# A change to a kernel

A Trainium2 kernel in raw Bass. Each change is traced through the code before it is run; then its result is given, and at the end why.

## The inputs

From the reference program:

~~~python
kernel_name = 'mk_flamingo_gated_d1_seqx_r4_3d1d4a'
~~~

The reference program's inputs, by name, type and shape:

~~~text
x: float32 [8, 512, 256]
ctx_1024: float32 [8, 512, 256]
g_xattn: float32 [1]
g_ffn: float32 [1]
L0_xattn_w_q: float32 [256, 256]
L0_xattn_b_q: float32 [256]
L0_xattn_w_k: float32 [256, 256]
L0_xattn_b_k: float32 [256]
L0_xattn_w_v: float32 [256, 256]
L0_xattn_b_v: float32 [256]
L0_xattn_w_o: float32 [256, 256]
L0_xattn_b_o: float32 [256]
L0_ffn_gate_w: float32 [8, 256]
L0_ffn_expert_w: float32 [8, 256, 256]
~~~

## The kernel

This version passes the check below. Parts that the changes do not touch are left out, as marked.

~~~python
from contextlib import ExitStack
import concourse.bass as bass
from concourse import mybir
ALU = mybir.AluOpType
ACT = mybir.ActivationFunctionType
F32 = mybir.dt.float32
F32R = mybir.dt.float32r
BF16 = mybir.dt.bfloat16
I32 = mybir.dt.int32
U32 = mybir.dt.uint32
AX_X = mybir.AxisListType.X
P = 128
EPS = 1e-5
NEG = -1e30
def bank_uses(short, pairs, banks):
    use, at = [], 0
# ... lines 17 to 20 left out
    last = {u: n for n, u in enumerate(use)}
    before = [last[u - banks] if u >= banks else last[at + u - banks] - len(use) for u in use]
    assert at % banks == 0
    return [u % banks for u in use], before
def attention_moe_kernel(nc, x, ctx, g_xattn, g_ffn, w_q, b_q, w_k, b_k, w_v, b_v, w_o, b_o,
                         gate_w, expert_w, out):
    B, T, D = x.shape
    E = gate_w.shape[0]
    HD = 16
    KD = D // P
    TT = T // P
    NT = B * TT
    PAIRS = P // (2 * HD)
    KB = 64
    NKB = T // KB
    TILES = KD * NKB * PAIRS
    BLOCKS = KD * NKB
    BANKS = 4
# ... lines 39 to 49 stand in the diff
    GC = P // TT
    ROUTE_STEPS = 6
    ROUTED = STEPS * SLOTS
    KEY_BLOCKS = 0, 7, 1, 6, 2, 5, 3, 4
    SHORT = [T - KB * kb <= T // 2 for _ in range(KD) for kb in KEY_BLOCKS]
    BANK_OF, READ_BEFORE = bank_uses(SHORT, PAIRS, BANKS)
    AT_CTX = 0, 1
    AT_PROJ = (7, 9), (12, 15), (33, 36), (43, 46)
    AT_XHAT = 28, 24
# ... lines 59 to 61 left out
    AT_GATE, AT_LOGITS, AT_RANK = 37, 43, 51
    AT_ATTN = 43, 11
    AT_X_STATS = 8, 13, 15, 19
# ... lines 65 to 71 stand in the diff
    PROJ = ("k", 0), ("k", 1), ("q", 0), ("q", 1)
    def queries(kb):
        return T - KB * kb
# ... lines 75 to 80 left out
    with ExitStack() as es:
# ... lines 82 to 84 left out
        def sb(name, shape, dt=F32):
            return es.enter_context(nc.sbuf_tensor(name, shape, dt))
        def sem(name):
            return es.enter_context(nc.semaphore(name))
        x_ring = sb("x_ring", [P, 4 * TT, D])
        ctx_in = sb("ctx_in", [P, TT, D])
        xhat = sb("xhat", [P, TT, D])
        ctxT = sb("ctxT", [P, KD, T])
        xhatT = sb("xhatT", [P, KD, T])
        split = sb("split", [P, 4, 2, T], F32R)
        kstack = [sb(f"kstack{h}", [P, PAIRS, 2, T], F32R) for h in range(KD)]
        qstack = [sb(f"qstack{h}", [P, PAIRS, T], F32R) for h in range(KD)]
        v_rows = sb("v_rows", [P, 2, NKB, 2 * PAIRS, 2 * HD])
# ... lines 98 to 103 left out
        wq = sb("wq", [P, KD, D])
        wk = sb("wk", [P, KD, D])
        wv = sb("wv", [P, KD, D])
        wo = sb("wo", [P, KD, D])
        bq = sb("bq", [P, KD])
        bk = sb("bk", [P, KD])
        bv_all = sb("bv_all", [P, 2, D])
        bo_all = sb("bo_all", [P, D])
        gates_in = sb("gates_in", [P, 2])
        gates = sb("gates", [P, 2])
        identity = sb("identity", [P, P])
# ... lines 115 to 117 left out
        stats = sb("stats", [P, TT, 6])
# ... lines 119 to 124 left out
        gate_rows = sb("gate_rows", [E, D])
        gateT = sb("gateT", [P, KD, GC])
        expert_rows = split[:].rearrange("p j h t -> p (j h t)").bitcast(F32).rearrange(
            "p (e d) -> p e d", d=D)
        expertT = sb("expertT", [P, KD, E, D])
# ... lines 130 to 135 stand in the diff
        top_rank = sb("top_rank", [P, TT])
        onehot = sb("onehot", [P, TT, E], BF16)
# ... lines 138 to 146 left out
        padding = sb("padding", [P, ROW])
# ... lines 148 to 163 left out
        pad_row = sb("pad_row", [1, E], I32)
        rows_in = sb("rows_in", [P, SLOTS, ROW])
        v_flat = v_rows[:].rearrange("p a k g d -> p (a k g d)")
        h_rows = v_flat[:, 0:SLOTS * D].rearrange("p (s d) -> p s d", d=D)
        hT = v_flat[:, SLOTS * D:(SLOTS + 4) * D].rearrange("p (s k t) -> p s k t", s=4, k=KD)
        scores_ps = es.enter_context(nc.psum_tensor("scores_ps", [P, BANKS, T], F32))
        attn_ps = es.enter_context(nc.psum_tensor("attn_ps", [P, KD, T], F32))
# ... lines 171 to 183 stand in the diff
        ln_stats = sem("ln_stats")
        ln_mean_var = sem("ln_mean_var")
# ... lines 186 to 192 left out
        xhatT_filled = [sem(f"xhatT_filled{k}") for k in range(KD)]
        xhatT_copied = [sem(f"xhatT_copied{k}") for k in range(KD)]
# ... lines 195 to 201 stand in the diff
        scores_done = sem("scores_done")
        half_scored = [sem(f"half_scored{h}") for h in range(KD)]
# ... lines 204 to 211 left out
        expertT_filled = sem("expertT_filled")
        expertT_copied = sem("expertT_copied")
# ... lines 214 to 219 stand in the diff
        x1_stats = sem("x1_stats")
        x1_mean_var = sem("x1_mean_var")
        x1_var_eps = sem("x1_var_eps")
        x1_rstd = sem("x1_rstd")
# ... lines 224 to 233 left out
        regions_stored = sem("regions_stored")
        padding_ready = sem("padding_ready")
        padding_stored = sem("padding_stored")
        counts_filled = sem("counts_filled")
# ... lines 238 to 249 stand in the diff
        out_rows = out.rearrange("b t d -> (b t) d")
        y_banks = attn_ps[:, 1], misc_ps[:, 0]
        hT_banks = [scores_ps[:, i, 0:D] for i in range(4)]
        expert_banks = [attn_ps[:, 0, 0:D], attn_ps[:, 1, 0:D], misc_ps[:, 0, 0:D], misc_ps[:, 1, 0:D]]
        block = es.enter_context(nc.Block())
        @block.sync
        def _(sp):
            def on_all(v):
                return v.rearrange("(a n) -> a n", a=1).partition_broadcast(P)
            def load_x(c):
                sp.dma_start(x_ring[:, bass.ds(TT * (c % 4), TT), :],
                             x_t[bass.ds(c, 1)].rearrange("a p t d -> (a p) t d")).then_inc(x_loaded, 16)
            def load_ctx(c):
                sp.dma_start(ctx_in[:], ctx_t[bass.ds(c, 1)].rearrange("a p t d -> (a p) t d"))\
                    .then_inc(ctx_loaded, 16)
            def store_split(c, j):
# ... lines 266 to 312 stand in the diff
                    load_ctx(b + 2)
# ... lines 314 to 333 stand in the diff
            sp.wait_ge(regions_stored, 16 * NT + 16)
            sp.wait_ge(plan_ready, 2)
            def load_tile(i, s, first):
                at = sp.value_load(tile_row[0:1, bass.ds(SLOTS * i + s, 1)], min_val=0,
                                   max_val=E * REGION)
                if not first:
                    sp.wait_ge(row_stored[s], 16 * i)
                sp.dma_start(rows_in[:, s, :], regions[bass.ds(at, P), :]).then_inc(tile_loaded[s], 16)
# ... lines 342 to 346 left out
            for s in range(SLOTS):
                sp.wait_ge(row_stored[s], 16 * STEPS)
        @block.gpsimd
        def _(pool):
# ... lines 351 to 358 left out
            for rows, base, done in ((P, KB, consts_zeroed), (KB, 0, consts_ready)):
# ... lines 360 to 362 left out
                last.then_inc(done, 1)
                pool.wait_ge(done, 2 if rows == P else 1)
# ... lines 365 to 380 left out
            nc.gpsimd.iota(padding[:, ID:ID + 1].bitcast(U32), pattern=[[0, 1]], base=B * T,
                           channel_multiplier=1).then_inc(padding_ready, 1)
            nc.gpsimd.affine_select(out=upto[:], in_=upto[:], compare_op=ALU.is_ge, fill=0.0, base=0,
                                    pattern=[[1, E], [-1, E]], channel_multiplier=0)
# ... lines 385 to 392 stand in the diff
            def x_row(c, t):
                return x_ring[:, bass.ds(TT * (c % 4) + t, 1), :].rearrange("p a d -> p (a d)")
            def centre(c, ts):
                if 0 in ts:
                    for k in range(KD):
                        pool.wait_ge(xhatT_filled[k], c)
# ... lines 399 to 419 left out
            def x1_rstd_of(c):
                pool.wait_ge(x1_var_eps, c + 1)
                nc.gpsimd.tensor_tensor(x1_rows[:, :, RSTD], x1_eps[:], minus_half[:], ALU.pow)\
                    .then_inc(x1_rstd, 1)
            def scatter(c, t):
                if t == 0:
# ... lines 426 to 431 stand in the diff
            def scale_v(b, blk):
                if blk < 0:
# ... lines 434 to 444 left out
                nc.gpsimd.tensor_tensor(v_scaled[:, slot], rows,
                                        z_inv[:, slot, :].unsqueeze(2).to_broadcast([P, PAIRS, 2 * HD]),
                                        ALU.mult).then_inc(v_scaled_done, 1)
            def iteration(b, first=False, ln=True):
                for blk in range(BLOCKS):
# ... lines 450 to 460 left out
                        if blk in (9, 11):
                            normalise_x(b + 2, range(blk - 9, blk - 7))
# ... lines 463 to 473 stand in the diff
                iteration(b)
# ... lines 475 to 479 left out
            for t in range(TT):
# ... lines 481 to 487 stand in the diff
                    .then_inc(row_stored[s], 16)
            last_id = nc.gpsimd.to_reg(B * T - 1)
            with pool.Fori(1, STEPS + 1) as count:
                for s in range(SLOTS):
                    store_tile(count, s)
        @block.tensor
        def _(pe):
# ... lines 495 to 499 left out
            def transpose_ctx(c, k):
                if k == 0:
                    pe.wait_ge(ctx_loaded, 16 * (c + 1))
                    if not (isinstance(c, int) and c < 2):
                        pe.wait_ge(seen_ready, c - 1)
                    elif c == 1:
                        pe.wait_ge(proj_lo[3], c)
                transposes(misc_ps[:, k], ctx_in, k).then_inc(ctxT_filled[k], 1)
            def transpose_xhat(c, k):
                pe.wait_ge(xhat_ready, c + 1)
                if k == 1 or isinstance(c, int) and c < 2:
                    pe.wait_ge(proj_lo[k], c + 1)
                else:
                    pe.wait_ge(y_added[1], c - 1)
                transposes(misc_ps[:, k], xhat, k).then_inc(xhatT_filled[k], 1)
            def project(c, j, k):
                a, m = PROJ[j]
                src, w = (ctxT, wk) if a == "k" else (xhatT, wq)
                if k == 0:
                    for i in range(KD):
                        pe.wait_ge(ctxT_copied[i] if a == "k" else xhatT_copied[i], c + 1)
                    if j == 3:
                        pe.wait_ge(proj_lo[2], c + 1)
                half = nc.tensor.matmul(misc_ps[:, PROJ_BANK[j], :], w[:, k, P * m:P * (m + 1)], src[:, k, :],
                                        start=(k == 0), stop=(k == KD - 1))
                if k == KD - 1:
                    half.then_inc(proj_filled[j], 1)
            def project_v(c, i, t):
                if t == 0:
                    if i == 1:
                        pe.wait_ge(v_copied[0], c + 1)
                    elif not (isinstance(c, int) and c == 0):
                        pe.wait_ge(attn_copied[0], c)
                cols = slice(P * (2 * i + t), P * (2 * i + t + 1))
                for k in range(KD):
                    last = nc.tensor.matmul(attn_ps[:, 0, D * t:D * (t + 1)], ctxT[:, k, cols],
                                            wv[:, k, :], start=(k == 0), stop=(k == KD - 1))
                if t == 1:
                    last.then_inc(v_filled[i], 1)
            def project_out(c, i, t, bank_free=None, count=0):
                if t == 0:
# ... lines 541 to 543 left out
                    else:
                        pe.wait_ge(bank_free, count)
# ... lines 546 to 553 left out
            def transpose_x1(c, k, bank_free=None, count=0):
                for i in range(2):
                    pe.wait_ge(y_added[i], c + 1)
                if k == 1 and bank_free is not None:
                    pe.wait_ge(bank_free, count)
# ... lines 559 to 634 left out
            def prepare(c, n):
                for k in range(KD):
                    if n == AT_CTX[k]:
                        transpose_ctx(c, k)
                    if n == AT_XHAT[k]:
                        transpose_xhat(c, k)
                    for j in range(4):
                        if n == AT_PROJ[j][k]:
                            project(c, j, k)
                for i in range(2):
                    for t in range(2):
                        if n == AT_V[i][t]:
                            project_v(c, i, t)
# ... lines 648 to 671 left out
            def iteration(b, first=False, prep=True):
                for n in range(TILES):
# ... lines 674 to 681 left out
                    elif n in AT_EXPERT:
                        e = AT_EXPERT.index(n)
                        if e == 0:
                            pe.wait_ge(experts_in, 32)
                            pe.wait_ge(xhatT_copied[1], B)
                        elif e == 1:
                            pe.wait_ge(y_added[1], B - 1)
                        elif e == 5:
                            pe.wait_ge(logits_read, B - 1)
                        else:
# ... lines 692 to 709 stand in the diff
                iteration(b)
# ... lines 711 to 717 left out
            transpose_x1(B - 1, 1, expertT_copied, E)
# ... lines 719 to 721 left out
            pe.wait_ge(seen_ready, B + 1)
# ... lines 723 to 736 stand in the diff
                    pe.wait_ge(expert_read[s + 4], i)
                for k in range(KD):
# ... lines 739 to 753 stand in the diff
                step(i)
# ... lines 755 to 768 stand in the diff
            def split_hi(c, j):
# ... lines 770 to 776 stand in the diff
            def copy_attn(b, h):
                act.wait_ge(pv_done, BLOCKS * b + NKB * (h + 1))
                nc.scalar.copy(attnT[:, h, :], attn_ps[:, h, :]).then_inc(attn_copied[h], 1)
            def exps(b, n, first):
                blk, g = divmod(n, PAIRS)
                slot = blk % RING
                act.wait_ge(max_done, TILES * b + n + 1)
# ... lines 784 to 786 left out
                nc.scalar.activation(probs[:, slot, g, 0:L], score_columns(n, L), ACT.Exp,
                                     bias=neg_max[:, slot, g:g + 1],
                                     accum_out=z_sum[:, slot, g:g + 1]).then_inc(exp_done, 1)
            def prepare(c, n):
                if n == AT_CTX[0]:
                    if not (isinstance(c, int) and c == 0):
                        act.wait_ge(v_filled[1], c)
                    copy(ctxT[:, 0, :], misc_ps[:, 0, :], ctxT_filled[0], c + 1, ctxT_copied[0])
                if n == AT_XHAT[0]:
                    if not (isinstance(c, int) and c == 0):
                        act.wait_ge(proj_filled[3], c)
                    copy(xhatT[:, 0, :], misc_ps[:, 0, :], xhatT_filled[0], c + 1, xhatT_copied[0])
                for j in range(4):
                    if n == AT_PROJ[j][1]:
                        split_hi(c, j)
            def copy_x1T(c, k):
                copy(x1T[:, k, :], (attn_ps[:, 1, :], misc_ps[:, 1, :])[k], x1T_filled[k], c + 1,
# ... lines 804 to 820 stand in the diff
                        copy_x1T(b - 1, AT_X1T.index(n))
                    if n == AT_GATE and not first:
                        copy_logits(b - 1)
# ... lines 824 to 831 stand in the diff
            iteration(B - 1, last=True)
            copy_attn(B - 1, 1)
# ... lines 834 to 864 stand in the diff
                nc.vector.scalar_tensor_tensor(
                    split_order(split[:, j, 1, :], j), natural(misc_ps[:, PROJ_BANK[j], :]),
                    (bk if a == "k" else bq)[:, m:m + 1],
                    split_order(split[:, j, 0, :], j).bitcast(F32), ALU.add, ALU.subtract).then_inc(proj_lo[j], 1)
            def copy_v(c, i, s):
                if s == 0:
                    dve.wait_ge(v_filled[i], c + 1)
                for head in range(2):
                    dst = v_rows[64 * head:64 * (head + 1), bass.ds(c % 2, 1),
                                 4 * i + s:4 * i + s + 3:2, :, HD * head:HD * (head + 1)]
                    src = attn_ps[64 * s:64 * (s + 1), 0, :].rearrange(
                        "p (t g s d) -> p s t g d", t=2, s=2, d=HD)[:, head]
                    bias = bv_all[64 * s:64 * (s + 1)].rearrange(
                        "p t (g s d) -> p s t g d", s=2, d=HD)[:, head]
                    last = nc.vector.tensor_tensor(dst.rearrange("p a t g d -> p (a t) g d"), src,
                                                   bias, ALU.add)
                if s == 1:
                    last.then_inc(v_copied[i], 1)
            def add_y(b, i):
                dve.wait_ge(y_filled[i], b + 1)
                if i == 0:
                    dve.wait_ge(resid_ready, b + 1)
                    dve.wait_ge(regions_stored, 16 * TT * b + 16)
# ... lines 888 to 893 left out
            def finish(c, n):
# ... lines 895 to 921 left out
                if n == AT_LOGITS:
                    dve.wait_ge(logits_filled, c + 1)
                    nc.vector.reduce_max(best[:], logits, AX_X).then_inc(route, 1)
                if n == AT_LOGITS + 1:
# ... lines 926 to 929 left out
                    nc.vector.tensor_tensor(ranked[:], ranked[:], first_wins[:], ALU.mult)\
                        .then_inc(route, 1)
                if n == AT_LOGITS + 2:
                    after(c, 2)
                    nc.vector.reduce_max(top_rank[:], ranked[:], AX_X).then_inc(route, 1)
                if n == AT_LOGITS + 3:
# ... lines 936 to 941 stand in the diff
                        .then_inc(rank_read, 1)
                    with nc.allow_low_precision(reason="counts up to NT, exact in bfloat16"):
                        nc.vector.reduce_sum(batch_seen[:], onehot[:].rearrange("p t e -> p e t"), AX_X)\
                            .then_inc(route, 1)
                if n == AT_RANK + 1:
                    dve.wait_ge(rank_read, c + 1)
                    nc.vector.tensor_tensor(place[:], place[:], onehot[:], ALU.mult).then_inc(route, 1)
                if n == AT_RANK + 2:
                    after(c, 5)
                    nc.vector.reduce_sum(dest_f[:], place[:], AX_X).then_inc(route, 1)
# ... lines 952 to 956 left out
            def maxes(b, n, first):
                blk, g = divmod(n, PAIRS)
                L = queries(KEY_BLOCKS[blk % NKB])
                if not SHORT[blk]:
                    dve.wait_ge(scores_done, TILES * b + n + 1)
                    nc.vector.tensor_reduce(neg_max[:, blk % RING, g:g + 1], score_columns(n, L),
                                            AX_X, ALU.max, negate=True).then_inc(max_done, 1)
                elif n % 2 == 0:
                    dve.wait_ge(scores_done, TILES * b + n + 2)
                    both = scores_ps[:, BANK_OF[n], :].rearrange("p (a q) -> p a q", a=2)[:, :, 0:L]
                    nc.vector.tensor_reduce(neg_max[:, blk % RING, g:g + 2], both,
                                            AX_X, ALU.max, negate=True).then_inc(max_done, 2)
            def invert_z(b, blk):
                if blk < 0:
                    b, blk = b - 1, blk + BLOCKS
                dve.wait_ge(exp_done, TILES * b + PAIRS * (blk + 1))
                nc.vector.reciprocal(z_inv[:, blk % RING, :], z_sum[:, blk % RING, :])\
                    .then_inc(zinv_done, 1)
            def layernorm(c, n):
                if n in AT_X_STATS:
                    t = AT_X_STATS.index(n)
                    if t == 0:
                        dve.wait_ge(x_loaded, 16 * (c + 1))
                    row = x_ring[:, bass.ds(TT * (c % 4) + t, 1), :].rearrange("p a d -> p (a d)")
# ... lines 981 to 1001 left out
            def prepare(c, n):
                if n == AT_CTX[1]:
                    if not (isinstance(c, int) and c == 0):
                        dve.wait_ge(v_filled[1], c)
                    dve.wait_ge(ctxT_filled[1], c + 1)
                    nc.vector.tensor_copy(ctxT[:, 1, :], misc_ps[:, 1, :]).then_inc(ctxT_copied[1], 1)
                if n == AT_XHAT[1]:
                    dve.wait_ge(xhatT_filled[1], c + 1)
                    if not (isinstance(c, int) and c == 0):
                        dve.wait_ge(proj_filled[3], c)
                    nc.vector.tensor_copy(xhatT[:, 1, :], misc_ps[:, 1, :]).then_inc(xhatT_copied[1], 1)
                for j in range(4):
                    if n == AT_PROJ[j][1] + LO_LATER:
                        split_lo(c, j)
                for i in range(2):
# ... lines 1017 to 1026 stand in the diff
                        layernorm(b + 2, n)
# ... lines 1028 to 1041 stand in the diff
                iteration(b)
            iteration(B - 2, ln=False)
# ... lines 1044 to 1057 left out
            nc.vector.tensor_tensor(pad_row[:], counts, region_base[0:1, 0, :], ALU.add)\
                .then_inc(plan_ready, 1)
# ... lines 1060 to 1069 left out
            then(nc.vector.tensor_tensor(in_region[:], tile_no[:, :, 0], first_tile[:], ALU.subtract))
            then(nc.vector.scalar_tensor_tensor(in_region[:], expert_f[:], float(E), in_region[:],
                                                ALU.is_lt, ALU.mult))
            then(nc.vector.scalar_tensor_tensor(row_f[:], expert_f[:], float(REGION // P), in_region[:],
                                                ALU.mult, ALU.add))
# ... lines 1075 to 1107 stand in the diff
def kernel(**inputs):
    import numpy as _np
# ... lines 1110 to 1124 left out
~~~

## The check

Each version is built for the chip and then run in the instruction-level simulator with its race detector on. The run must end, and the outputs must be finite and agree with the reference within bounds. A version can fail by a data race, a semaphore race, a deadlock, NaN or inf, wrong values, a read of memory that it has not written, or a refusal by the build. The simulator fills memory that was never written with NaN and refuses most reads of bytes that still belong to an earlier tile.

## Change 1, to the kernel above

~~~diff
--- before.py
+++ after.py
@@ -39,11 +39,11 @@
     RING = 4
     LAG = 3
     SCALE = HD ** -0.5
-    WEIGHT_DMAS = 4 + 2 * KD + 2 + 1 + 2
     STACK_DMAS = 2 * 2 * 4
     assert SCALE == 0.25 and KD == 2 and NKB == 8 and TT == 4 and E == 8 and B >= 3
     ROW = D + 4
     ID, MEAN, VAR, RSTD = D, D + 1, D + 2, D + 3
+    SHIFT = MEAN
     REGION = B * T + P
     SLOTS = 8
     STEPS = -(-(NT + E) // SLOTS)
@@ -65,7 +65,8 @@
     AT_X_VAR = 22, 25
     AT_X1_STATS = 25, 26, 27, 29
     AT_X1_VAR = 31, 32
-    LO_LATER = 2
+    LO_LATER = 3
+    AT_IDENTITY = 8, 10
     AT_EXPERT = 22, 28, 33, 38, 44, 50, 55, 60
     EXPERT_BANK = 1, 0, 0, 0, 0, 1, 1, 1
     PROJ_BANK = 0, 1, 0, 0
@@ -130,6 +131,7 @@
         first_wins = sb("first_wins", [P, TT, E])
         x1_rows = sb("x1_rows", [P, TT, ROW])
         x1T = sb("x1T", [P, KD, T])
+        gated_identity = xhat[:, 0:KD, :]
         gate_mean = sb("gate_mean", [E, 1])
         best = sb("best", [P, TT])
         ranked = sb("ranked", [P, TT, E])
@@ -171,13 +173,19 @@
         misc_ps = es.enter_context(nc.psum_tensor("misc_ps", [P, 2, T], F32))
         split_dram = nc.dram_tensor("split_dram", [B, 4, 2, P, T], F32, kind="Internal").ap()
         regions = nc.dram_tensor("regions", [E * REGION + P, ROW], F32, kind="Internal").ap()
-        weights_in = sem("weights_in")
+        wk_loaded = sem("wk_loaded")
+        wq_loaded = sem("wq_loaded")
+        wv_loaded = sem("wv_loaded")
+        wo_loaded = sem("wo_loaded")
+        gates_loaded = sem("gates_loaded")
         experts_in = sem("experts_in")
         x_loaded = sem("x_loaded")
         ctx_loaded = sem("ctx_loaded")
         consts_zeroed = sem("consts_zeroed")
         consts_ready = sem("consts_ready")
-        zeros_ready = sem("zeros_ready")
+        kstack_zeroed = sem("kstack_zeroed")
+        v_zeroed = sem("v_zeroed")
+        gateT_zeroed = sem("gateT_zeroed")
         gates_ready = sem("gates_ready")
         wq_scaled = sem("wq_scaled")
         wo_scaled = sem("wo_scaled")
@@ -195,7 +203,7 @@
         proj_filled = [sem(f"proj_filled_{a}{m}") for a, m in PROJ]
         proj_hi = [sem(f"proj_hi_{a}{m}") for a, m in PROJ]
         proj_lo = [sem(f"proj_lo_{a}{m}") for a, m in PROJ]
-        split_stored = [sem(f"split_stored{h}") for h in range(KD)]
+        split_stored = [sem(f"split_stored_{a}{m}") for a, m in PROJ]
         stack_loaded = [sem(f"stack_loaded{h}") for h in range(KD)]
         v_filled = [sem(f"v_filled{i}") for i in range(2)]
         v_copied = [sem(f"v_copied{i}") for i in range(2)]
@@ -214,6 +222,9 @@
         gateT_filled = sem("gateT_filled")
         gateT_copied = sem("gateT_copied")
         gate_step = sem("gate_step")
+        gated_identity_zeroed = sem("gated_identity_zeroed")
+        gated_identity_ready = sem("gated_identity_ready")
+        shift_ready = sem("shift_ready")
         gate_centred = sem("gate_centred")
         x1T_filled = [sem(f"x1T_filled{k}") for k in range(KD)]
         x1T_copied = [sem(f"x1T_copied{k}") for k in range(KD)]
@@ -238,12 +249,11 @@
         plan = sem("plan")
         plan_ready = sem("plan_ready")
         tile_loaded = [sem(f"tile_loaded{s}") for s in range(SLOTS)]
-        h_ready = [sem(f"h_ready{s}") for s in range(SLOTS)]
-        hT_filled = [sem(f"hT_filled{s}") for s in range(SLOTS)]
-        hT_copied = [sem(f"hT_copied{s}") for s in range(SLOTS)]
-        expert_filled = [sem(f"expert_filled{s}") for s in range(SLOTS)]
+        h_ready = sem("h_ready")
+        hT_filled = sem("hT_filled")
+        hT_copied = sem("hT_copied")
+        expert_filled = sem("expert_filled")
         expert_read = [sem(f"expert_read{s}") for s in range(SLOTS)]
-        row_ready = [sem(f"row_ready{s}") for s in range(SLOTS)]
         row_stored = [sem(f"row_stored{s}") for s in range(SLOTS)]
         x_t = x.rearrange("b (t p) d -> b p t d", p=P)
         ctx_t = ctx.rearrange("b (t p) d -> b p t d", p=P)
@@ -266,47 +276,57 @@
                 sp.wait_ge(proj_lo[j], c + 1)
                 sp.wait_ge(proj_hi[j], c + 1)
                 sp.dma_start(split_dram[bass.ds(c, 1), j].rearrange("a h p t -> (a p) h t"),
-                             split[:, j].bitcast(F32)).then_inc(split_stored[PROJ[j][1]], 16)
-            def load_stack(c, h):
-                for a, stack in enumerate((kstack[h], qstack[h])):
-                    for head in range(2):
-                        for prod in range(4):
-                            part = prod % 2 if a == 0 else prod // 2
-                            src = split_dram[bass.ds(c, 1), 2 * a + h, part].rearrange(
-                                "a (g s d) t -> s (a d) g t", s=2, d=HD)[head]
-                            row = 64 * head + HD * prod
-                            dst = stack[row:row + HD, :, head, :] if a == 0 else stack[row:row + HD, :, :]
-                            sp.dma_start(dst.bitcast(F32), src).then_inc(stack_loaded[h], 16)
-            load_ctx(0)
-            load_x(0)
-            sp.dma_start(gate_rows[:], gate_w).then_inc(experts_in, 16)
-            for dst, w in ((wk, w_k), (wv, w_v), (wq, w_q), (wo, w_o)):
-                sp.dma_start(dst[:], w.rearrange("(k p) n -> p k n", p=P)).then_inc(weights_in, 16)
-            for dst, v in ((bq, b_q), (bk, b_k)):
+                             split[:, j].bitcast(F32)).then_inc(split_stored[j], 16)
+            def load_stack(c, h, a, free=None, count=0):
+                stack = (kstack, qstack)[a][h]
+                sp.wait_ge(split_stored[2 * a + h], 16 * (c + 1))
+                if free is not None:
+                    sp.wait_ge(free, count)
+                for head in range(2):
+                    for prod in range(4):
+                        part = prod % 2 if a == 0 else prod // 2
+                        src = split_dram[bass.ds(c, 1), 2 * a + h, part].rearrange(
+                            "a (g s d) t -> s (a d) g t", s=2, d=HD)[head]
+                        row = 64 * head + HD * prod
+                        dst = stack[row:row + HD, :, head, :] if a == 0 else stack[row:row + HD, :, :]
+                        sp.dma_start(dst.bitcast(F32), src).then_inc(stack_loaded[h], 16)
+            def load_bias(dst, v, done):
                 for k in range(KD):
                     sp.dma_start(dst[:, k:k + 1], v.rearrange("(k p a) -> k p a", p=P, a=1)[k])\
-                        .then_inc(weights_in, 16)
+                        .then_inc(done, 16)
+            def load_weights(dst, w, done):
+                sp.dma_start(dst[:], w.rearrange("(k p) n -> p k n", p=P)).then_inc(done, 16)
+            load_ctx(0)
+            load_bias(bk, b_k, wk_loaded)
+            load_weights(wk, w_k, wk_loaded)
+            load_x(0)
+            load_bias(bq, b_q, wq_loaded)
+            load_weights(wq, w_q, wq_loaded)
+            sp.dma_start(gate_rows[:], gate_w).then_inc(experts_in, 16)
+            for i, g in enumerate((g_xattn, g_ffn)):
+                sp.dma_start(gates_in[:, i:i + 1], on_all(g)).then_inc(gates_loaded, 16)
+            load_weights(wv, w_v, wv_loaded)
             for i in range(2):
-                sp.dma_start(bv_all[:, i, :], on_all(b_v)).then_inc(weights_in, 16)
-            sp.dma_start(bo_all[:], on_all(b_o)).then_inc(weights_in, 16)
-            for i, g in enumerate((g_xattn, g_ffn)):
-                sp.dma_start(gates_in[:, i:i + 1], on_all(g)).then_inc(weights_in, 16)
+                sp.dma_start(bv_all[:, i, :], on_all(b_v)).then_inc(wv_loaded, 16)
+            store_split(0, 0)
+            load_weights(wo, w_o, wo_loaded)
+            sp.dma_start(bo_all[:], on_all(b_o)).then_inc(wo_loaded, 16)
+            load_stack(0, 0, 0)
+            store_split(0, 2)
             load_x(1)
+            load_stack(0, 0, 1)
             for k in range(KD):
                 sp.wait_ge(ctxT_filled[k], 1)
             load_ctx(1)
-            for j in (0, 1, 2):
-                store_split(0, j)
-            sp.wait_ge(split_stored[0], 32)
-            load_stack(0, 0)
+            store_split(0, 1)
             store_split(0, 3)
             def iteration(b, first=False, tokens=True, prep=True):
                 if not first:
                     sp.wait_ge(half_scored[1], b)
                 if tokens:
                     load_x(b + 2)
-                sp.wait_ge(split_stored[1], 32 * (b + 1))
-                load_stack(b, 1)
+                load_stack(b, 1, 0)
+                load_stack(b, 1, 1)
                 if tokens:
                     for k in range(KD):
                         sp.wait_ge(ctxT_filled[k], b + 2)
@@ -314,20 +334,21 @@
                 if prep:
                     for j in (0, 1, 2):
                         store_split(b + 1, j)
-                    sp.wait_ge(split_stored[0], 32 * (b + 2))
-                    sp.wait_ge(half_scored[0], b + 1)
-                    load_stack(b + 1, 0)
+                    load_stack(b + 1, 0, 0, half_scored[0], b + 1)
+                    load_stack(b + 1, 0, 1)
                     store_split(b + 1, 3)
+            sp.wait_ge(x_loaded, 32)
             iteration(0, first=True)
             with sp.Fori(1, B - 2) as b:
                 iteration(b)
             iteration(B - 2, tokens=False)
-            sp.wait_ge(split_stored[1], 32 * B)
+            for j in range(4):
+                sp.wait_ge(split_stored[j], 16 * B)
             sp.dma_start(expert_rows, expert_w.rearrange("e (k p) h -> p (e k) h", p=P))\
                 .then_inc(experts_in, 16)
             iteration(B - 1, tokens=False, prep=False)
             sp.wait_ge(plan_ready, 1)
-            for e in range(E):
+            for e in range(E // 2):
                 at = sp.value_load(pad_row[0:1, e:e + 1], min_val=e * REGION, max_val=e * REGION + B * T)
                 sp.dma_start(regions[bass.ds(at, P), :], padding[:]).then_inc(padding_stored, 16)
             sp.wait_ge(padding_stored, 16 * E)
@@ -385,8 +406,6 @@
             nc.gpsimd.affine_select(out=earlier_bf[:], in_=earlier_bf[:], compare_op=ALU.is_gt, fill=0.0,
                                     base=0, pattern=[[1, P]], channel_multiplier=-1)\
                 .then_inc(consts_ready, 1)
-            pool.wait_ge(padding_ready, 1)
-            pool.dma_start(regions[E * REGION:E * REGION + P, :], padding[:]).then_inc(regions_stored, 16)
             def rstd_of(c):
                 pool.wait_ge(ln_var_eps, c + 1)
                 nc.gpsimd.tensor_tensor(rstd[:], var_eps[:], minus_half[:], ALU.pow).then_inc(ln_rstd, 1)
@@ -426,6 +445,7 @@
                     pool.wait_ge(padding_ready, 1)
                     pool.wait_ge(dest_ready, c + 1)
                     pool.wait_ge(x1_rstd, c + 1)
+                    pool.wait_ge(shift_ready, c + 1)
                 nc.gpsimd.indirect_dma_start(
                     regions[:, :], bass.IndirectOffsetOnAxis(ap=dest[:, t:t + 1], axis=0),
                     x1_rows[:, t, :], None).then_inc(regions_stored, 16)
@@ -463,11 +483,15 @@
                     if blk in (14, 15) and not first:
                         for t in range(2):
                             scatter(b - 1, 2 * (blk - 14) + t)
-            pool.wait_ge(wo_scaled, 1)
             rstd_of(0)
+            for i in range(2):
+                nc.gpsimd.memset(v_rows[:, i], 0.0).then_inc(v_zeroed, 1)
             rstd_of(1)
             centre(1, range(TT))
             normalise_x(1, range(TT))
+            pool.wait_ge(padding_ready, 1)
+            pool.dma_start(regions[E * REGION:E * REGION + P, :], padding[:]).then_inc(regions_stored, 16)
+            pool.wait_ge(wo_scaled, 1)
             residual(0, range(TT))
             iteration(0, first=True)
             with pool.Fori(1, B - 2) as b:
@@ -481,7 +505,7 @@
                 scatter(B - 1, t)
             def store_tile(count, s):
                 pool.wait_ge(padding_ready, 1)
-                pool.wait_ge(row_ready[s], count)
+                pool.wait_ge(expert_read[s], count)
                 nc.gpsimd.indirect_dma_start(
                     out_rows, bass.IndirectOffsetOnAxis(ap=rows_in[:, s, ID:ID + 1].bitcast(U32), axis=0),
                     rows_in[:, s, 0:D], None, bounds_check=last_id, oob_is_err=False)\
@@ -692,18 +716,30 @@
                             pe.wait_ge(expertT_copied, e)
                         transpose_expert(e)
             pe.wait_ge(consts_ready, 1)
+            transpose_ctx(0, 0)
+            transpose_ctx(0, 1)
+            pe.wait_ge(wk_loaded, 48)
+            for k in range(KD):
+                project(0, 0, k)
+            for k in range(KD):
+                project(0, 1, k)
+            transpose_xhat(0, 0)
+            transpose_xhat(0, 1)
+            pe.wait_ge(wq_scaled, 2)
+            for j in (2, 3):
+                for k in range(KD):
+                    project(0, j, k)
             pe.wait_ge(gate_centred, 1)
             for k in range(KD):
                 last = nc.tensor.transpose(attn_ps[:, 0, E * k:E * (k + 1)],
                                            gate_rows[:, P * k:P * (k + 1)], identity[0:E, 0:E])
             last.then_inc(gateT_filled, 1)
-            for n in range(TILES):
-                if n == 4:
-                    pe.wait_ge(weights_in, 16 * WEIGHT_DMAS)
-                    pe.wait_ge(wq_scaled, 2)
-                    pe.wait_ge(gateT_copied, 1)
-                prepare(0, n)
-            pe.wait_ge(zeros_ready, 1)
+            pe.wait_ge(wv_loaded, 48)
+            pe.wait_ge(gateT_copied, 1)
+            for i in range(2):
+                for t in range(2):
+                    project_v(0, i, t)
+            pe.wait_ge(kstack_zeroed, 2)
             pe.wait_ge(consts_ready, 2)
             iteration(0, first=True)
             with pe.Fori(1, B - 1) as b:
@@ -723,14 +759,14 @@
             nc.tensor.matmul(attn_ps[:, 0, 0:E], ones_bf[:], seen[:], start=True, stop=True)\
                 .then_inc(counts_filled, 1)
             def transpose_h(i, s):
-                pe.wait_ge(h_ready[s], i + 1)
+                pe.wait_ge(h_ready, SLOTS * i + s + 1)
                 for k in range(KD):
                     last = nc.tensor.transpose(hT_banks[s % 4][:, P * k:P * (k + 1)],
                                                h_rows[:, s, P * k:P * (k + 1)], identity[:])
-                last.then_inc(hT_filled[s], 1)
+                last.then_inc(hT_filled, 1)
             def times_expert(i, s, first):
                 e = pe.value_load(tile_expert[0:1, bass.ds(SLOTS * i + s, 1)], min_val=0, max_val=E - 1)
-                pe.wait_ge(hT_copied[s], i + 1)
+                pe.wait_ge(hT_copied, SLOTS * i + s + 1)
                 if s >= 4:
                     pe.wait_ge(expert_read[s - 4], i + 1)
                 elif not first:
@@ -739,15 +775,16 @@
                     last = nc.tensor.matmul(expert_banks[s % 4], hT[:, s % 4, k, :],
                                             expertT[:, k, bass.ds(e, 1), :].rearrange("p a f -> p (a f)"),
                                             start=(k == 0), stop=(k == KD - 1))
-                last.then_inc(expert_filled[s], 1)
+                last.then_inc(expert_filled, 1)
             pe.wait_ge(plan_ready, 2)
             transpose_h(0, 0)
+            transpose_h(0, 1)
             def step(i, first=False, last=False):
                 for s in range(SLOTS):
-                    if s < SLOTS - 1:
-                        transpose_h(i, s + 1)
+                    if s + 2 < SLOTS:
+                        transpose_h(i, s + 2)
                     elif not last:
-                        transpose_h(i + 1, 0)
+                        transpose_h(i + 1, s + 2 - SLOTS)
                     times_expert(i, s, first)
             step(0, first=True)
             with pe.Fori(1, STEPS - 1) as i:
@@ -755,14 +792,6 @@
             step(STEPS - 1, last=True)
         @block.scalar
         def _(act):
-            act.wait_ge(gateT_filled, 1)
-            nc.scalar.copy(gateT[:, :, 0:E], attn_ps[:, 0, 0:KD * E].rearrange("p (k e) -> p k e", k=KD))\
-                .then_inc(gateT_copied, 1)
-            act.wait_ge(weights_in, 16 * WEIGHT_DMAS)
-            nc.scalar.activation(gates[:], gates_in[:], ACT.Tanh).then_inc(gates_ready, 1)
-            nc.scalar.mul(wq[:], wq[:], SCALE).then_inc(wq_scaled, 1)
-            nc.scalar.mul(bq[:], bq[:], SCALE).then_inc(wq_scaled, 1)
-            act.wait_ge(wq_scaled, 2)
             def copy(dst, src, filled, count, copied):
                 act.wait_ge(filled, count)
                 nc.scalar.copy(dst, src).then_inc(copied, 1)
@@ -770,7 +799,7 @@
                 a, m = PROJ[j]
                 act.wait_ge(proj_filled[j], c + 1)
                 if not (isinstance(c, int) and c == 0):
-                    act.wait_ge(split_stored[m], 32 * c)
+                    act.wait_ge(split_stored[j], 16 * c)
                 nc.scalar.activation(split_order(split[:, j, 0, :], j), natural(misc_ps[:, PROJ_BANK[j], :]),
                                      ACT.Identity,
                                      bias=(bk if a == "k" else bq)[:, m:m + 1]).then_inc(proj_hi[j], 1)
@@ -804,17 +833,10 @@
                      x1T_copied[k])
             def copy_logits(c):
                 copy(logitsT[:], attn_ps[:, 1, 0:P], logitsT_filled, c + 1, logitsT_copied)
-            def copy_expert(e):
-                act.wait_ge(expertT_filled, e + 1)
-                nc.scalar.activation(expertT[:, :, e, :],
-                                     misc_ps[:, EXPERT_BANK[e], :].rearrange("p (k f) -> p k f", k=KD), ACT.Copy,
-                                     scale=gates[:, 1:2]).then_inc(expertT_copied, 1)
             def iteration(b, first=False, last=False):
                 for n in range(TILES):
                     if not last:
                         prepare(b + 1, n)
-                    elif n in AT_EXPERT:
-                        copy_expert(AT_EXPERT.index(n))
                     if n == AT_ATTN[1] and not first:
                         copy_attn(b - 1, 1)
                     if n in AT_X1T and not first:
@@ -824,8 +846,20 @@
                     if n == AT_ATTN[0]:
                         copy_attn(b, 0)
                     exps(b, n, first)
-            for n in range(TILES):
+            prepare(0, AT_CTX[0])
+            act.wait_ge(wk_loaded, 48)
+            prepare(0, AT_PROJ[0][1])
+            act.wait_ge(wq_loaded, 48)
+            nc.scalar.mul(wq[:], wq[:], SCALE).then_inc(wq_scaled, 1)
+            nc.scalar.mul(bq[:], bq[:], SCALE).then_inc(wq_scaled, 1)
+            act.wait_ge(wq_scaled, 2)
+            for n in (AT_XHAT[0], AT_PROJ[1][1], AT_PROJ[2][1], AT_PROJ[3][1]):
                 prepare(0, n)
+            act.wait_ge(gates_loaded, 32)
+            nc.scalar.activation(gates[:], gates_in[:], ACT.Tanh).then_inc(gates_ready, 1)
+            act.wait_ge(gateT_filled, 1)
+            nc.scalar.copy(gateT[:, :, 0:E], attn_ps[:, 0, 0:KD * E].rearrange("p (k e) -> p k e", k=KD))\
+                .then_inc(gateT_copied, 1)
             iteration(0, first=True)
             with act.Fori(1, B - 1) as b:
                 iteration(b)
@@ -834,31 +868,49 @@
             for k in range(KD):
                 copy_x1T(B - 1, k)
             copy_logits(B - 1)
-            with act.Fori(0, STEPS) as i:
+            act.wait_ge(plan_ready, 1)
+            for e in range(E // 2, E):
+                at = act.value_load(pad_row[0:1, e:e + 1], min_val=e * REGION, max_val=e * REGION + B * T)
+                act.dma_start(regions[bass.ds(at, P), :], padding[:]).then_inc(padding_stored, 16)
+            def normalise(i, s):
+                act.wait_ge(tile_loaded[s], 16 * (i + 1))
+                nc.scalar.activation(h_rows[:, s, :], rows_in[:, s, 0:D], ACT.Identity,
+                                     bias=rows_in[:, s, SHIFT:SHIFT + 1],
+                                     scale=rows_in[:, s, RSTD:RSTD + 1]).then_inc(h_ready, 1)
+            def step(i, last=False):
                 for s in range(SLOTS):
-                    copy(hT[:, s % 4].rearrange("p k t -> p (k t)"), hT_banks[s % 4], hT_filled[s], i + 1,
-                         hT_copied[s])
+                    copy(hT[:, s % 4].rearrange("p k t -> p (k t)"), hT_banks[s % 4], hT_filled,
+                         SLOTS * i + s + 1, hT_copied)
+                    if s + 4 < SLOTS:
+                        normalise(i, s + 4)
+                    elif not last:
+                        normalise(i + 1, s + 4 - SLOTS)
+            for s in range(4):
+                normalise(0, s)
+            with act.Fori(0, STEPS - 1) as i:
+                step(i)
+            step(STEPS - 1, last=True)
         @block.vector
         def _(dve):
-            for h in range(KD):
+            def zero_stack(h):
                 nc.vector.memset(kstack[h][0:64, :, 1, :].bitcast(F32), 0.0)
-                nc.vector.memset(kstack[h][64:128, :, 0, :].bitcast(F32), 0.0)
-            nc.vector.memset(gateT[:, :, E:], 0.0)
-            nc.vector.memset(v_rows[:], 0.0).then_inc(zeros_ready, 1)
-            dve.wait_ge(experts_in, 16)
-            nc.vector.reduce_sum(gate_mean[:], gate_rows[:], AX_X).then_inc(gate_step, 1)
-            dve.wait_ge(gate_step, 1)
-            nc.vector.tensor_scalar(gate_mean[:], gate_mean[:], 1.0 / D, None, ALU.mult)\
-                .then_inc(gate_step, 1)
-            dve.wait_ge(gate_step, 2)
-            nc.vector.tensor_scalar(gate_rows[:], gate_rows[:], gate_mean[:], None, ALU.subtract)\
-                .then_inc(gate_centred, 1)
-            dve.wait_ge(gates_ready, 1)
-            nc.vector.tensor_scalar(wo[:], wo[:], gates[:, 0:1], None, ALU.mult)
-            nc.vector.tensor_scalar(bo_all[:], bo_all[:], gates[:, 0:1], None, ALU.mult)\
-                .then_inc(wo_scaled, 1)
-            def tile_stats(c, t, row):
-                nc.vector.bn_stats(stats[:, t, :], row)
+                nc.vector.memset(kstack[h][64:128, :, 0, :].bitcast(F32), 0.0).then_inc(kstack_zeroed, 1)
+            def centre_gate():
+                dve.wait_ge(experts_in, 16)
+                nc.vector.memset(gateT[:, :, E:], 0.0).then_inc(gateT_zeroed, 1)
+                nc.vector.reduce_sum(gate_mean[:], gate_rows[:], AX_X).then_inc(gate_step, 1)
+                dve.wait_ge(gate_step, 1)
+                nc.vector.tensor_scalar(gate_mean[:], gate_mean[:], 1.0 / D, None, ALU.mult)\
+                    .then_inc(gate_step, 1)
+                dve.wait_ge(gate_step, 2)
+                nc.vector.tensor_scalar(gate_rows[:], gate_rows[:], gate_mean[:], None, ALU.subtract)\
+                    .then_inc(gate_centred, 1)
+            def scale_wo():
+                dve.wait_ge(gates_ready, 1)
+                dve.wait_ge(wo_loaded, 32)
+                nc.vector.tensor_scalar(wo[:], wo[:], gates[:, 0:1], None, ALU.mult)
+                nc.vector.tensor_scalar(bo_all[:], bo_all[:], gates[:, 0:1], None, ALU.mult)\
+                    .then_inc(wo_scaled, 1)
             def split_lo(c, j):
                 a, m = PROJ[j]
                 dve.wait_ge(proj_hi[j], c + 1)
@@ -936,6 +988,11 @@
                     after(c, 3)
                     nc.vector.tensor_tensor(onehot[:], ranked[:], over_experts(top_rank[:]), ALU.is_equal)\
                         .then_inc(onehot_ready, 1)
+                if n == AT_RANK - 1:
+                    dve.wait_ge(x1_rstd, c + 1)
+                    nc.vector.scalar_tensor_tensor(x1_rows[:, :, SHIFT], x1_rows[:, :, MEAN], -1.0,
+                                                   x1_rows[:, :, RSTD], ALU.mult, ALU.mult)\
+                        .then_inc(shift_ready, 1)
                 if n == AT_RANK:
                     dve.wait_ge(rank_filled, c + 1)
                     nc.vector.tensor_tensor(place[:], rank, region_base[:], ALU.add)\
@@ -1017,10 +1074,32 @@
                     for s in range(2):
                         if n == AT_V[i][1] + s:
                             copy_v(c, i, s)
+            def gate_identity(n):
+                if n == AT_IDENTITY[0]:
+                    for k in range(KD):
+                        dve.wait_ge(xhatT_filled[k], B)
+                    nc.vector.memset(gated_identity, 0.0).then_inc(gated_identity_zeroed, 1)
+                if n == AT_IDENTITY[1]:
+                    dve.wait_ge(gated_identity_zeroed, 1)
+                    for k in range(KD):
+                        last = nc.vector.tensor_scalar(gated_identity[:, k, P * k:P * (k + 1)],
+                                                       identity[:], gates[:, 1:2], None, ALU.mult)
+                    last.then_inc(gated_identity_ready, 1)
+            def copy_expert(e):
+                dve.wait_ge(expertT_filled, e + 1)
+                if e == 0:
+                    dve.wait_ge(gated_identity_ready, 1)
+                nc.vector.scalar_tensor_tensor(
+                    expertT[:, :, e, :], misc_ps[:, EXPERT_BANK[e], :].rearrange("p (k f) -> p k f", k=KD),
+                    gates[:, 1:2], gated_identity, ALU.mult, ALU.add).then_inc(expertT_copied, 1)
             def iteration(b, first=False, ln=True, prep=True):
                 for n in range(TILES):
                     if prep:
                         prepare(b + 1, n)
+                    else:
+                        gate_identity(n)
+                        if n in AT_EXPERT:
+                            copy_expert(AT_EXPERT.index(n))
                     if not first:
                         finish(b - 1, n)
                     if ln:
@@ -1028,14 +1107,28 @@
                     if n % PAIRS == 0 and not (first and n < 2 * PAIRS):
                         invert_z(b, n // PAIRS - 2)
                     maxes(b, n, first)
+            zero_stack(0)
             for n in range(TILES):
                 layernorm(0, n)
+            prepare(0, AT_CTX[1])
             normalise_first()
-            dve.wait_ge(zeros_ready, 1)
-            for n in range(TILES):
-                prepare(0, n)
+            centre_gate()
+            split_lo(0, 0)
+            split_lo(0, 1)
+            prepare(0, AT_XHAT[1])
+            zero_stack(1)
+            split_lo(0, 2)
+            split_lo(0, 3)
+            dve.wait_ge(v_zeroed, 1)
+            dve.wait_ge(wv_loaded, 48)
+            for i in range(2):
+                for s in range(2):
+                    copy_v(0, i, s)
             for n in range(TILES):
                 layernorm(1, n)
+            scale_wo()
+            dve.wait_ge(v_zeroed, 2)
+            dve.wait_ge(gateT_zeroed, 1)
             dve.wait_ge(consts_ready, 2)
             iteration(0, first=True)
             with dve.Fori(1, B - 2) as b:
@@ -1075,33 +1168,13 @@
             nc.vector.tensor_scalar(tile_expert[:], expert_f[:], float(E - 1), None, ALU.min)
             nc.vector.tensor_scalar(tile_row[:], row_f[:], float(P), None, ALU.mult)\
                 .then_inc(plan_ready, 1)
-            def normalise(i, s):
-                dve.wait_ge(tile_loaded[s], 16 * (i + 1))
-                nc.vector.tensor_scalar(h_rows[:, s, :], rows_in[:, s, 0:D], rows_in[:, s, MEAN:MEAN + 1],
-                                        rows_in[:, s, RSTD:RSTD + 1], ALU.subtract, ALU.mult)\
-                    .then_inc(h_ready[s], 1)
-            def weigh(i, s):
-                dve.wait_ge(expert_filled[s], i + 1)
-                nc.vector.scalar_tensor_tensor(h_rows[:, s, :], h_rows[:, s, :], gates[:, 1:2],
-                                               expert_banks[s % 4], ALU.mult, ALU.add)\
-                    .then_inc(expert_read[s], 1)
             def add_rows(i, s):
-                dve.wait_ge(expert_read[s], i + 1)
-                nc.vector.tensor_tensor(rows_in[:, s, 0:D], rows_in[:, s, 0:D], h_rows[:, s, :], ALU.add)\
-                    .then_inc(row_ready[s], 1)
-            def step(i, last=False):
+                dve.wait_ge(expert_filled, SLOTS * i + s + 1)
+                nc.vector.tensor_tensor(rows_in[:, s, 0:D], rows_in[:, s, 0:D], expert_banks[s % 4],
+                                        ALU.add).then_inc(expert_read[s], 1)
+            with dve.Fori(0, STEPS) as i:
                 for s in range(SLOTS):
-                    weigh(i, s)
-                    if s < SLOTS - 3:
-                        normalise(i, s + 3)
-                    elif not last:
-                        normalise(i + 1, s + 3 - SLOTS)
                     add_rows(i, s)
-            for s in range(3):
-                normalise(0, s)
-            with dve.Fori(0, STEPS - 1) as i:
-                step(i)
-            step(STEPS - 1, last=True)
 _INS = ["x", "ctx_1024", "g_xattn", "g_ffn", "L0_xattn_w_q", "L0_xattn_b_q", "L0_xattn_w_k",
         "L0_xattn_b_k", "L0_xattn_w_v", "L0_xattn_b_v", "L0_xattn_w_o", "L0_xattn_b_o",
         "L0_ffn_gate_w", "L0_ffn_expert_w"]
~~~

### Trace

1. The diff, in order.
- Constants: `WEIGHT_DMAS` goes; `SHIFT = MEAN`; `LO_LATER` 2 to 3; `AT_IDENTITY = 8, 10`.
- `gated_identity` aliases `xhat[:, 0:KD, :]`.
- Semaphores: `weights_in` split into five, `zeros_ready` into three, `split_stored` per projection, routed-phase counts shared across slots, `row_ready` dropped.
- SP: load order, `load_stack` halved, four padding stores instead of eight.
- Pool: v_rows zeroing, later padding DMA, `shift_ready` wait, store on `expert_read`.
- PE: explicit prologue, `transpose_h` two ahead.
- ACT: new prologue, four padding stores, `normalise`; loses `copy_expert`.
- DVE: new prologue, shift, gated identity, `copy_expert`, one-op `add_rows`.

2. Load counts. `wk_loaded` gets two bias columns plus the matrix, 48; `wq_loaded` likewise 48; `wv_loaded` 16+32=48; `wo_loaded` 32; gates 32. Every wait takes the full total.

3. Can `x_loaded >= 16` be met by `load_x(1)`? `load_x(1)` follows `load_stack(0,0,0)`, which waits `split_stored[0]`, hence `proj_lo[0]`. DVE issues `split_lo(0, 0)` after all of `layernorm(0, n)`, so its wait for 16 has passed. `load_x(2)` follows `sp.wait_ge(x_loaded, 32)`. Closed.

4. Does the prologue deadlock? PE transposes ctx; ACT copies bank 0, DVE bank 1 after `layernorm(0)`. PE projects j=0 into bank 0 and j=1 into bank 1 after both `ctxT_copied`. ACT runs `prepare(0, 9)` = `split_hi(0,0)`, scales wq, then takes n=28 before n=15, so it waits `xhatT_filled[0]` before `split_hi(0,1)`. `transpose_xhat(0,0)` waits only `xhat_ready` and `proj_lo[0]`; DVE gives both before `split_lo(0,1)`. ACT then proceeds, `proj_lo[1]` comes, and `transpose_xhat(0,1)` runs. j=2 waits `wq_scaled` 2 and both copies; j=3 waits `proj_lo[2]`. No cycle. `centre_gate` needs only `gate_rows`, queued before SP's first `store_split`.

5. Do the `prepare` calls trigger extra work? ACT's n values 0, 9, 28, 15, 36, 46 each match one test. DVE's 1 and 24 match CTX and XHAT; the lo points are 12, 18, 39, 49. `AT_V` is left out; no printed line puts it there.

6. SP order: `store_split(0,0)`, wo loads, k stack, `store_split(0,2)`, x1, q stack, ctx(1), stores 1 and 3. Nothing before `split_lo(0,3)` needs x1 or wo: `scale_wo` and `layernorm(1)` come after `copy_v`. wv is queued before the first blocking store. Closed.

7. Zeroing. `v_zeroed` 1 precedes `copy_v(0)`, which writes half 0; 2 precedes iteration 0, whose prepare writes half 1. PE waits `kstack_zeroed` 2; the stack DMAs write head 0 on rows 0–63 and head 1 on 64–127, disjoint from the zeroed halves. `gateT_zeroed` is waited by DVE before iteration 0, whose later increments reach PE before any gating. Scaled `wo` reaches PE the same way, through DVE's maxes of iteration 0.

8. `split_stored[2*a+h]`: PROJ is k0,k1,q0,q1, so (a=1,h=0) is 2. Correct. `split_hi` waits `16*c` on the same j, ordering store c before store c+1's increments. `kstack[0]` reload waits `half_scored[0]`; the q half follows on SP. Stack total remains 8+8=16 DMAs. Expert load over `split` waits all four at 16·B.

9. `LO_LATER=3`: `project(c,3)` at PE n=43 waits `proj_lo[2]`, issued on DVE at 39. The last, 49, lies near the rank matmul. Could rank overwrite bank 0 early? Its `onehot` input is made at n=46, already before the old point 48, so that input never ordered it; the rank matmul's own waits are left out.

10. Shift: `(MEAN * -1) * RSTD`, in place, after `x1_rstd >= c+1`, so Pool has written RSTD. Scatter waits `shift_ready`. ACT computes `rstd*x - mean*rstd`, the old `(x-mean)*rstd`. The Pool slot of `x1_rstd_of` is left out; variance ends at 32, well before 50.

11. Gated identity. The memset at n=8 of the last iteration waits `xhatT_filled[k] >= B`; those transposes are in iteration B-2. Block k holds gate·I at columns 128k, the same (k, p, f) layout as `expertT`. Result: row + h·(gW+gI) = row + g·hW + g·h, the old sum. `scalar_tensor_tensor` has one PSUM tensor, one SBUF tensor and a pointer scalar: legal.

12. Does moving `copy_expert` to DVE deadlock? At n=28 DVE waits expert 1 before `finish(…,28)`, and PE waits `y_added[1]` B-1 first. `AT_X1_STATS` reads row tile 2 at n=27, so the y add is at 27 or earlier. At n=50 PE waits `logits_read`; DVE's printed logits work is at 43–44. Expert 0 at 22 waits `xhatT_copied[1]`, from the previous iteration. No cycle in the printed lines.

13. Padding: SP e=0–3, ACT e=4–7, total 128 = 16·E. ACT waits `plan_ready` 1. Padding rows start at the count, after the scattered rows, so they are disjoint.

14. Routed pipeline. ACT normalises 0–3, then copy s and normalise s+4: the order gives `h_ready = 8i+s+1`. PE transposes 0, 1, then s+2 before expert s. Bank of s+2 was used by s-2, whose `hT_copied` PE waited at expert s-2. ACT's copy s overwrites `hT` slot of s-4; `transpose_h(s)` follows expert s-3 on PE, and the Trainium skill's TensorE page says matmuls complete in order. At the trip end, s=6 transposes (i+1,0), normalised at s=4 of trip i.

15. Can ACT stall at (i, s=4) on tile (i+1,0)? It needs `row_stored[0]`, from `expert_read[0]`, from expert (i,0), which needs only copies 0 and transposes to 2. No cycle. The last trip omits both extra calls.

16. `add_rows` waits `expert_filled = 8i+s+1`, so ACT's read of `rows_in` has finished through h_ready, transpose, copy and expert. Its `expert_read[s]` frees the bank and releases the store: one write, one count. `h_rows` reuse follows the copy of that slot.

17. Forecast: no fault follows from the printed lines. The riskiest new access is DVE's write of `gated_identity` over `xhat`, closed by `dve.wait_ge(xhatT_filled[k], B)`; the remaining doubt lies in unprinted tail and scheduling lines. The version should pass.

Verdict before the run: it passes the check (chance of passing: 80 in 100).

### Result

The version passed the check.

## Why change 1 passed

A near version failed with a semaphore race:

~~~text
SemaphoreRace: DVE (I-4283) waits for semaphore $106 x_loaded >= 32, which can be met by SP (I-83) (incremented it to 32) and also by SP (I-102) (incremented it to 48): on hardware the wait may pass after either.
~~~

From that version to this one:

~~~diff
--- before.py
+++ after.py
@@ -338,4 +338,5 @@
                     load_stack(b + 1, 0, 1)
                     store_split(b + 1, 3)
+            sp.wait_ge(x_loaded, 32)
             iteration(0, first=True)
             with sp.Fori(1, B - 2) as b:
~~~

The place where the near version broke was the `x_loaded` count. DVE's `layernorm(1, n)` waits `dve.wait_ge(x_loaded, 16 * (c + 1))`, that is 32. Each `load_x` adds 16, so I-83, reaching 32, is `load_x(1)`, and I-102, reaching 48, is `load_x(2)` in `iteration(0, first=True)`.

The near version differs by one line, `sp.wait_ge(x_loaded, 32)`. Without it, `first=True` skips the `half_scored[1]` wait. SP's last wait on DVE before `load_x(2)` is for `proj_lo[3]`, and DVE signals that before `copy_v` and `layernorm(1)`. So `load_x(2)` may be in flight with `load_x(1)` while the wait for 32 is pending, and either can meet that wait, which is what the message reports. The added line lets `load_x(2)` issue only after `load_x(1)` has landed, so 32 has one meaning.

The rule comes from the message, and the Trainium skill's DMA page supports it: two DMAs in flight on one semaphore can fill each other's count. The earlier wait for 16 is kept apart by `load_stack(0, 0, 0)`, which needs `proj_lo[0]`, signalled after `layernorm(0, n)`.

`load_x(2)` and the wait for 32 also stand in the kernel before the change.

On a chip. No chip run of this version is shown, and a pass in the simulator leaves that open.

The trace in hindsight. Step 3 decided it: it quoted `sp.wait_ge(x_loaded, 32)` and placed `load_x(2)` after it. It tested only the wait for 16 and never set out `layernorm(1)`'s wait for 32, which the near version broke. Step 17 ranked the `gated_identity` write as riskiest instead.

Step 15 is false in "which needs only copies 0 and transposes to 2": for i of 1 or more, expert (i,0) also waits `pe.wait_ge(expert_read[s + 4], i)`, with s = 0. That count comes from the previous trip, so no cycle follows.

Steps 5, 9, 10 and 12 rest partly on left-out lines. The pass settles, for the simulator, the deadlock doubts of steps 4, 12 and 15 and the early-overwrite doubt of step 9.

To carry over. When a prologue's loads are reordered and successive DMAs share one counting semaphore, check for each waited count that the next DMA cannot issue until the earlier one has landed or that wait has passed.
